# A change to a kernel

A Trainium2 kernel in raw Bass. Each change is traced through the code before it is run; then its result is given, and at the end why.

## The inputs

From the reference program:

~~~python
kernel_name = 'mk_vit_tower_d1_tok_img768_r4_7cfedf'
~~~

The reference program's inputs, by name, type and shape:

~~~text
x: float32 [64, 12, 224, 224]
L0_tok_channel_weights: float32 [12, 192]
L0_attn_w_qkv: float32 [192, 576]
L0_attn_w_proj: float32 [192, 192]
L0_attn_b_proj: float32 [192]
L0_ffn_router_w: float32 [8, 192]
L0_ffn_w1: float32 [8, 192, 768]
L0_ffn_b1: float32 [8, 768]
L0_ffn_w2: float32 [8, 768, 192]
L0_ffn_b2: float32 [8, 192]
~~~

## The kernel

This version passes the check below. Parts that the changes do not touch are left out, as marked.

~~~python
from contextlib import ExitStack
import numpy as np
import concourse.bass as bass
from concourse import mybir
ALU = mybir.AluOpType
ACT = mybir.ActivationFunctionType
F32 = mybir.dt.float32
BF16 = mybir.dt.bfloat16
I32 = mybir.dt.int32
U32 = mybir.dt.uint32
AX = mybir.AxisListType
B, C, IMG, PATCH = 64, 12, 224, 16
G = IMG // PATCH
NTOK = G * G
E = 192
HEADS, HD = 12, 16
NE, FF = 8, 768
EPS = 1e-5
IPS = 4
STEPS = B // IPS
TOK = NTOK // 2
NT = 2 * IPS
EIGHTH = PATCH * PATCH // 8
GROUPS = IPS * C // 16
NSUM = GROUPS * NTOK
U = C + 1
NF = U * (U + 1) // 2
FOFF = [sum(U - a for a in range(i)) for i in range(U)]
HV = HD + 1
NV = HEADS * HV
ATT = E + U
KA = (ATT + 1) // 2
KB = ATT - KA
RES = E + NE
ROW = E + NE + 1
T = 512
TP = T // 128
MC = FF // 128
KH = E // 2
KC = E - 128 + 1
FB = 5
TOKENS = B * NTOK
CAP = TOKENS + T
IDLE = NE * CAP
CHUNKS = 14
XSLOTS = 7
HALVES = 2
SUMS = NSUM // (CHUNKS * HALVES)
TILES_PER_STEP = 3
PRO = 4
WIDE = 2
MIDDLE = (STEPS - PRO + WIDE) * TILES_PER_STEP
TU = TP // 2
TAIL = 7
TILES = MIDDLE + TAIL * TILES_PER_STEP
# ... lines 56 to 60 left out
_C = {}
_W = 0
# ... lines 63 to 68 left out
CONSTS = _W
def constants():
    c = np.zeros((128, CONSTS), np.float32)
    def put(name, a, rows):
        o, w = _C[name]
        c[:rows, o:o + w] = np.asarray(a, np.float32).reshape(rows, w)
    put("ident", np.eye(128), 128)
    w = IPS * C
    put("mixinit", np.eye(w, 2 * w), w)
    put("spread", np.tile(np.eye(C), (1, IPS)), C)
    put("block", np.kron(np.eye(IPS), np.ones((C, C))), w)
    first = np.zeros((U, NF))
    second = np.zeros((U, NF))
    once = np.ones(NF)
    for i in range(U):
        for k in range(i, U):
            f = FOFF[i] + k - i
            first[i, f] = second[k, f] = 1
            if i == k:
                once[f] = 0.5
    put("self", np.concatenate([first * once, second], 1), U)
    put("selg", np.concatenate([first * once, second, second * once, first], 1), U)
    e00 = np.zeros((U, U))
    e00[0, 0] = 1
    put("e00", e00, U)
    wv = np.zeros((U, HEADS, HV))
    wv[0, :, HD] = 1
    put("wvinit", wv, U)
    put("iota", np.tile(np.arange(NE), (128, 1)), 128)
    put("base", np.tile(np.arange(NE) * CAP, (128, 1)), 128)
    t = np.arange(NT)
    put("ids", (t % IPS) * NTOK + (t // IPS) * TOK + np.arange(TOK)[:, None], TOK)
    put("tri", np.arange(TOK)[:, None] < np.where(np.arange(128) < TOK, np.arange(128), 0), TOK)
    pad = np.arange(TOKENS, TOKENS + T, dtype=np.int32).reshape(128, TP)
    return c, pad
STEP_ALONE = """S1 S2 P P S3 P P P P P P P P P P P S4 S5 P P P P S6.0 S6.1 S6.2 S6.3 S7.0 P P S7.1 S8.0 S8.1 S8.2 P S8.3 P
    S10 R V.0 V.1 V.2 P V.3 P P S11 P S9 Q0 Q1 P P Q2 P Q3""".split()
ORDER = [
    """S1 P P L J M2 S2 P N0 N1 N2 X0 M3 N3 P P X1 P S3 S4 P I M4 M5 P P Y N4 S5 N5""".split(),
    """M0 M1 M2 X0 S6.0 P S6.1 N0 N1 S6.2 P M3 X1 N2 P N3 P S6.3 S7.0 <A S7.1 P P S8.0 L M4 M5 J S8.1 P P P P""".split(),
    """M0 S8.2 S8.3 S10 R <A P <N4 <N5 <Y M1 M2 <I V.0 S11 N0 P X0 M3 V.1 S9 N1 V.2 N2 Q0 P V.3 X1 M4 Q1 Q2 P
       Q3 L P I P M5""".split(),
    """M0 <A <Y <N3 <N4 <N5 <J P P P M1""".split(),
]
LAST = """P S1 S2 S3 P P P P P P P P P S4 S5 P P P G0 S6.0 S6.1 S6.2 S6.3 S7.0 P S7.1 P G4 P P S8.0 S8.1 S8.2 S8.3 S10
    R V.0 V.1 V.2 P V.3 P P P S11 P G2 S9 Q0 P Q1 Q2 Q3 P G3 P P P P""".split()
TAIL_ORDER = [
    """N0 M2 X0 M3 X1 L J N1 M4 M5""".split(),
    """M0 M1 <N2 <Y M2 <N3 <N4 <N5 <I N0 N1 X0 M3 L X1 N2 J M4 I M5 <A N3 N4 N5""".split(),
    """M0 <Y <A M1 M2 X0 N0 M3 X1 N1 M4 M5 N2 L J A N3 N4 I N5 Y""".split(),
    """M0 M1""".split(),
]
PARTS = CHUNKS * HALVES
assert STEP_ALONE.count("P") == sum(o.count("P") for o in ORDER) == LAST.count("P") == PARTS
def vit_layer(nc, x, cw, w_qkv, w_proj, b_proj, router, w1, w2, b2, consts, padids, out):
    rows_d = nc.dram_tensor("rows_d", [IDLE + T, ROW], F32, kind="Internal").ap()
    b2_d = nc.dram_tensor("b2_d", [NE, 3, E], BF16, kind="Internal").ap()
    with ExitStack() as ctx:
        def sb(name, shape, dt=F32):
            return ctx.enter_context(nc.sbuf_tensor(name, shape, dt))
        def sem(name):
            return ctx.enter_context(nc.semaphore(name))
        ps = ctx.enter_context(nc.psum_tensor("ps", [128, 8, 512], F32))
# ... lines 132 to 140 left out
        b2s = sb("b2s", [NE, 3, E], BF16)
        pad = sb("pad", [128, TP, ROW])
        padi = sb("padi", [128, TP], I32)
        xbuf = sb("xbuf", [128, XSLOTS, HALVES, SUMS, EIGHTH])
# ... lines 145 to 177 left out
        sloti = sb("sloti", [TOK, 2 * NT], I32)
        rows = sb("rows", [TOK, NT, ROW])
        endi = sb("endi", [1, NE], I32)
        cons = sb("cons", [128, NE])
        pend = sb("pend", [128, NE])
        pmax = sb("pmax", [128, NE])
        pidx = sb("pidx", [128, NE], U32)
        pick = sb("pick", [128, 8])
        hotE = sb("hotE", [128, 3, NE])
        tmpE = sb("tmpE", [128, NE])
        seli = sb("seli", [1, 3, 2], I32)
        avail = sb("avail", [128, NE])
        xr = sb("xr", [128, 3, TP, ROW])
        w1a = sb("w1a", [128, 3, FF])
        w1b = sb("w1b", [KC, 3, FF])
        w2a = sb("w2a", [128, NE, MC, E])
        b2t = sb("b2t", [128, NE, E], BF16)
        xa = sb("xa", [128, 3, T])
        xb = sb("xb", [KC, 3, T])
        hid = sb("hid", [128, 3, T])
        ridx = sb("ridx", [128, 3, TP], I32)
        gmul = sb("gmul", [128, TP, NE])
        gate = sb("gate", [128, 3, TP])
        ys = sb("ys", [128, 3, TP, E])
        def part_of(t):
            flat = t.rearrange("p a b -> p (a b)") if len(t.shape) == 3 else t.rearrange("p a b c -> p (a b c)")
            used = [0]
            def view(rows, *dims):
                n = int(np.prod(dims))
                used[0] += n
                v = flat[0:rows, used[0] - n:used[0]]
                names = " ".join("abc"[:len(dims)])
                return v.rearrange(f"p ({names}) -> p {names}", **{k: d for k, d in zip("abc", dims)})
            return view
        in_hid, in_xr = part_of(hid[:]), part_of(xr[:])
        repeat = in_hid(IPS * C, IPS * C * 8)
        resT = in_hid(KH, 4, KA)
        qk = in_hid(HD, 2, HEADS, U)
        atmp = in_hid(NF, 2, NF)
        amat = in_hid(U, HEADS, U)
        afac = in_xr(NF, 2, 2 * NF).rearrange("p a (b f) -> p a b f", b=2)
        cws, cwc, rts = in_xr(C, E), in_xr(C, E), in_xr(NE, E)
        b2f = in_xr(NE, 2, E)
        gram, cwT, rtT = in_xr(C, C + IPS * C), in_xr(KH, 2, U), in_xr(KH, 2, NE)
        pos = prod[:].rearrange("p t c -> p (t c)")[:, 0:NT * NE]
        bmat = ys[0:U].rearrange("p a n e -> p (a n e)")[:, 0:HEADS * 2 * NF].rearrange("p (h f) -> p h f", h=HEADS)
        wqkv = w1a[0:KH].rearrange("p b f -> p (b f)")[:, 0:2 * 3 * E].rearrange("p (a f) -> p a f", a=2)
        def const(name, rows=128):
            o, w = _C[name]
            return cst[0:rows, o:o + w]
        d_cst, d_cw, d_w, d_b2, d_pad = sem("d_cst"), sem("d_cw"), sem("d_w"), sem("d_b2"), sem("d_pad")
        d_x = [sem(f"d_x{i}") for i in range(XSLOTS)]
        d_h1, d_scat, d_add = sem("d_h1"), sem("d_scat"), sem("d_add")
        d_rows = [sem(f"d_rows{i}") for i in range(3)]
        d_w1 = [sem(f"d_w1_{i}") for i in range(3)]
        d_w2 = sem("d_w2")
        SETUP = {
            "pool": ["zeros", "fills", "pad"],
            "dve": ["copies", "cwc", "router", "cwT", "rtT", "gram", "wide", "mix", "mixg", "b2", "amat"]
# ... lines 237 to 242 left out
        def given(engine, name, ins):
            ins.then_inc(s_set[engine], 1)
        def set_wait(eng, engine, name):
            eng.wait_ge(s_set[engine], SETUP[engine].index(name) + 1)
# ... lines 247 to 262 left out
        s_slots = sem("slots_ready")
        s_pick = sem("tile_picked")
        s_free = sem("adds_landed")
        s_idx = sem("row_numbers_kept")
        s_xt, s_xa, s_xd = sem("rows_turned"), sem("xT_by_act"), sem("xT_by_dve")
        s_h, s_hT = sem("hidden_ready"), sem("hidden_gelu")
        s_n, s_y, s_ys = sem("chunk_added"), sem("y_ready"), sem("y_scaled")
        s_gate = sem("gate_ready")
        s_avail = sem("lists_counted")
        s_waits = sem("waits_passed")
        s_ends = sem("list_ends_ready")
        NUMB, TURN, RESB = (1, 2, 0, 1), (2, 0, 1, 2), (0, 1, 2, 0)
        USES = ("M0", "M1", "M2", "X0", "M3", "X1", "M4", "M5")
        def bank(b, name):
            return 3 + (len(USES) * b + USES.index(name)) % 3
        in_tail = [False]
        at_end = [False]
        def groups(j):
            if isinstance(j, int):
                return TP if j < MIDDLE else TU
            return TU if in_tail[0] else TP
        def ybank(g, b, n):
            return 6 + n // 2 if g == TP else (0, 6, 7)[b % 3]
        def yout(g, b, n):
            return ps[:, ybank(g, b, n), (n % 2) * E:(n % 2 + 1) * E]
        def adds_before(j):
            if groups(j) == TP:
                return j * (16 * TP) + 16 * TP
            return (j - MIDDLE) * (16 * TU) + 16 * TP * (MIDDLE + 1)
        def factors(h):
            return ps[0:NF, 3 + h % FB, 0:4 * NF].rearrange("p (a b f) -> p b a f", a=2, b=2)
        now = [0, -1]
        def loads_to(ahead, each):
            return (now[0] + (now[1] + ahead) // TILES_PER_STEP) * each + each
        wv3 = const("wvinit", U).rearrange("p (h v) -> p h v", h=HEADS)
        outv = out[0:TOKENS].rearrange("(b h p) e -> b p h e", h=2, p=TOK)
        def tiles_do(eng, handlers, s=None, i=None, with_tiles=True, with_step=True, pooling=True, last=False):
            part = 0
            lists = [LAST if last else STEP_ALONE]
            if with_tiles:
                lists = TAIL_ORDER if at_end[0] else ORDER
            for b, names in enumerate(lists):
                for name in names:
                    before = name[0] == "<"
                    if name[before] in "LJMXNYAI":
                        if with_tiles and name[before] in handlers:
                            now[:] = [i, b - before]
                            handlers[name[before]](i * TILES_PER_STEP + b - before, (b - before) % 3,
                                                   *([int(name[before + 1:])] if name[before + 1:] else []))
                    elif name[0] == "P":
                        if with_step and pooling and "P" in handlers:
                            handlers["P"](s, part)
                        part += 1
                    elif with_step:
                        stage, quarter = (name.split(".") + [""])[0:2] if name[0] != "Q" else ("Q", name[1:])
                        if stage in handlers:
                            handlers[stage](s, *([int(quarter)] if quarter else []))
        def schedule(eng, handlers, before_tail=None):
            tiles_do(eng, handlers, s=0, with_tiles=False)
            with eng.Fori(1, PRO - 1) as s:
# ... lines 323 to 337 left out
        def after_first(s):
            return not isinstance(s, int) or s > 0
        def later(stage):
            return lambda s, *a: stage(s, *a) if after_first(s) else None
        def wait_first(eng, signal, value):
            eng.wait_ge(signal, value)
            eng.sem_inc(s_waits, 1)
        block = ctx.enter_context(nc.Block())
        @block.sync
        def _(sp):
            sp.dma_start(cst[:], consts).then_inc(d_cst, 16)
            def load_chunk(s, k):
                sp.dma_start(xbuf[:, k % XSLOTS].rearrange("p h n w -> p (h n w)"),
                             x[bass.ds(s * (CHUNKS * 128) + k * 128, 128)]).then_inc(d_x[k % XSLOTS], 16)
            weights = [
                (wqkv, w_qkv.rearrange("(h p) f -> p h f", p=KH)),
# ... lines 354 to 379 left out
            def P(s, p):
                k = p // HALVES + XSLOTS
                if p % HALVES == HALVES - 1 and (k < CHUNKS or steps_left[0]):
                    sp.wait_ge(s_pooled, s * PARTS + PARTS + p + 1)
                    load_chunk(s + 1 + k // CHUNKS, k % CHUNKS)
            def load_rows(j, buf, listed, first=False):
                wait_first(sp, s_pick, j + 1)
                row = sp.value_load(seli[0:1, buf, 1:2], min_val=0, max_val=IDLE)
                if not first:
                    wait_first(sp, s_xt, j * 2 - 2)
                    wait_first(sp, s_idx, j - 1)
                wait_first(sp, d_scat, listed * (32 * NT))
                sp.wait_ge(d_h1, listed * 32)
                g = groups(j)
                sp.dma_start(xr[:, buf, 0:g], rows_d[bass.ds(row, 128 * g)]
                             .rearrange("(p n) c -> p n c", n=g)).then_inc(d_rows[buf], 16)
            def load_w1(j, buf, first=False):
                e = sp.value_load(seli[0:1, buf, 0:1], min_val=0, max_val=NE - 1)
                if not first:
                    wait_first(sp, s_hT, j * MC - 2 * MC + 2)
                sp.dma_start(w1a[:, buf], w1[bass.ds(e, 1), 0:128]
                             .rearrange("b p f -> p (b f)")).then_inc(d_w1[buf], 16)
                sp.dma_start(w1b[:, buf], w1[bass.ds(e, 1), 128:128 + KC]
                             .rearrange("b p f -> p (b f)")).then_inc(d_w1[buf], 16)
            listed = [None]
            steps_left = [True]
            def L(j, b):
                load_rows(j + 2, (b + 2) % 3, listed[0])
            def J(j, b):
                load_w1(j + 2, (b + 2) % 3)
            def S10(s):
                if isinstance(s, int) and s < PRO - 1:
                    for e in range(s * NE // (PRO - 1), (s + 1) * NE // (PRO - 1)):
                        sp.dma_start(w2a[:, e].rearrange("p m f -> p (m f)"), w2[e]).then_inc(d_w2, 16)
                sp.wait_ge(s_h1, s * IPS + IPS)
                for hf in range(2):
                    sp.dma_start(outv[bass.ds(s * IPS, IPS), :, hf].rearrange("b p e -> p b e"),
                                 h1s[:, hf * IPS:(hf + 1) * IPS, 0:E]).then_inc(d_h1, 16)
            def G4(s):
                for j in range(2):
                    load_rows(j, j, PRO - 1, first=True)
                    load_w1(j, j, first=True)
# ... lines 422 to 432 left out
            for e in range(NE):
                end = sp.value_load(endi[0:1, e:e + 1], min_val=e * CAP,
                                    max_val=e * CAP + TOKENS)
                sp.dma_start(rows_d[bass.ds(end, T)].rearrange("(p n) c -> p n c", n=TP), pad[:]).then_inc(d_pad, 16)
            sp.wait_ge(d_pad, 32 + 16 * NE)
            listed[0] = STEPS
            at_end[0] = True
            for i in range(WIDE):
                tiles_do(sp, handlers, i=i + MIDDLE // TILES_PER_STEP - WIDE, with_step=False)
            in_tail[0] = True
            with sp.Fori(0, TAIL) as i:
                tiles_do(sp, handlers, i=i + MIDDLE // TILES_PER_STEP, with_step=False)
            in_tail[0] = at_end[0] = False
            sp.wait_ge(d_add, adds_before(TILES))
            for buf in range(3):
                loads = (TILES + 4 - buf) // 3
                sp.wait_ge(d_rows[buf], 16 * loads)
                sp.wait_ge(d_w1[buf], 32 * loads)
        @block.gpsimd
        def _(pool):
            pool.sem_inc(s_free, 2)
            given("pool", "zeros", nc.gpsimd.memset(pad[:], 0.0))
            nc.gpsimd.memset(phi[:, :, 0:1], 1.0)
            nc.gpsimd.memset(att[:, :, ATT - 1:ATT], 1.0)
            nc.gpsimd.memset(mask[:], 0.0)
            nc.gpsimd.memset(ones[:], 1.0)
            nc.gpsimd.memset(cwT[:, :, 0:1], 0.0)
            nc.gpsimd.memset(b2t[:], 0.0)
            given("pool", "fills", nc.gpsimd.memset(rstd1[:], 1.0))
            pool.wait_ge(d_w, 16 * 7)
            set_wait(pool, "pool", "zeros")
            given("pool", "pad", nc.gpsimd.tensor_copy(pad[:, :, ROW - 1:ROW].bitcast(I32), padi[:].unsqueeze(2)))
            def Q(s, q):
                if q == 0:
                    wait_first(pool, s_norm, s * 4 + 4)
                    wait_first(pool, s_slots, s + 1)
                for t in (2 * q, 2 * q + 1):
                    for k in range(2):
                        pool.indirect_dma_start(
                            rows_d, bass.IndirectOffsetOnAxis(ap=sloti[:, k * NT + t:k * NT + t + 1], axis=0),
                            rows[:, t, :], None).then_inc(d_scat, 16)
            def A(j, b):
                g = groups(j)
                pool.wait_ge(d_add, adds_before(j))
                pool.sem_inc(s_free, 1)
                pool.wait_ge(s_idx, j + 1)
                wait_first(pool, s_ys, j * TP + 2 * TP)
                for n in range(g):
                    pool.indirect_dma_start(
                        out, bass.IndirectOffsetOnAxis(ap=ridx[:, b, n:n + 1], axis=0),
                        ys[:, b, n, :], None, compute_op=ALU.add).then_inc(d_add, 16)
            def G0(s):
                wait_first(pool, d_pad, 32)
                for n in range(TP):
                    pool.indirect_dma_start(
                        out, bass.IndirectOffsetOnAxis(ap=padi[:, n:n + 1], axis=0),
                        pad[:, n, 0:E], None, compute_op=ALU.add).then_inc(d_add, 16)
            schedule(pool, {"Q": Q, "A": A, "G0": G0})
        @block.scalar
        def _(act):
# ... lines 493 to 506 left out
            def S3(s):
                act.wait_ge(s_g, s + 1)
                copy(gts[:].rearrange("p i f -> p (i f)"), ps[0:U, 0, 0:IPS * NF]).then_inc(s_gts, 1)
                act.wait_ge(s_phT, s + 1)
                copy(phiT[:].rearrange("p (a b) -> p a b", a=2), ps[0:NF, 1:3, 0:IPS * TOK]).then_inc(s_phTs, 1)
            def S4(s):
                act.wait_ge(s_gw, s + 1)
                copy(gws[:].rearrange("p (a b) v -> p a (b v)", a=2), ps[0:NF, 0:2, 0:2 * NV]).then_inc(s_gws, 1)
            def S5(s):
                act.wait_ge(s_u, s + 1)
                hh = HEADS // 2
                w = hh * IPS * HV
                copy(us[:, 0:hh].rearrange("p h i v -> p (h i v)"), ps[0:NF, 2, 0:w])
                copy(us[:, hh:HEADS].rearrange("p h i v -> p (h i v)"), ps[0:NF, 0, 0:w]).then_inc(s_us, 1)
            def S7(s, g):
                act.wait_ge(s_turn, s * 4 + 2 * g + 1)
                copy(attA[:, g * IPS * TOK:(g + 1) * IPS * TOK],
                     ps[0:KA, TURN[2 * g], 0:IPS * TOK]).then_inc(s_tA, 1)
            def S8(s, q):
                if q == 0:
                    if after_first(s):
                        act.wait_ge(d_h1, s * 32)
                act.wait_ge(s_res, s * 4 + q + 1)
                copy(h1s[:, 2 * q:2 * q + 2, :],
                     ps[0:TOK, RESB[q], 0:2 * RES].rearrange("p (a r) -> p a r", a=2)).then_inc(s_h1, 1)
            def V(s, q):
                if q == 0:
                    act.wait_ge(s_gap, s + 1)
                    nc.scalar.activation(th[:], gap[:], ACT.Tanh, scale=0.5).then_inc(s_th, 1)
                    if after_first(s):
                        act.wait_ge(d_scat, s * (32 * NT))
                for t in (2 * q, 2 * q + 1):
                    last = nc.scalar.activation(rows[:, t, 0:E], h1s[:, t, 0:E], ACT.Identity,
                                                bias=shift2[:, t:t + 1], scale=rstd2[:, t:t + 1])
                last.then_inc(s_norm, 1)
            def M(j, b, m):
                act.wait_ge(s_h, j * MC + m + 1)
                act.wait_ge(s_n, j * MC + m + 1)
                g = groups(j)
                nc.scalar.activation(hid[:, m % 3, 0:128 * g], ps[:, bank(b, f"M{m}"), 0:128 * g],
                                     ACT.Gelu).then_inc(s_hT, 1)
            def X(j, b, q):
                if q == 1:
                    return
                nb = (b + 1) % 3
                g = groups(j + 1)
                act.wait_ge(s_xt, j * 2 + 3)
                copy(xa[:, nb, 0:128 * g], ps[:, bank(b, "X0"), 0:128 * g]).then_inc(s_xa, 1)
            def Y(j, b):
                act.wait_ge(s_gate, j + 1)
                act.wait_ge(s_free, j + 1)
                g = groups(j)
                for i in range(g):
                    if i == 0 and g == TP:
                        act.wait_ge(s_y, j + 1)
                    elif i == g - 2:
                        act.wait_ge(s_n, j * MC + MC + 3)
                    nc.scalar.activation(ys[:, b, i, :], yout(g, b, i), ACT.Copy,
                                         scale=gate[:, b, i:i + 1]).then_inc(s_ys, TP // g)
            def G2(s):
                now[:] = [0, -1]
                X(-1, -1, 0)
            def G3(s):
                now[:] = [0, 0]
                M(0, 0, 0)
                M(0, 0, 1)
            set_wait(act, "pe", "bmat")
            given("act", "bmat", copy(bmat.rearrange("p (a b) f -> p a (b f)", b=2), ps[0:U, 0:6, 0:4 * NF]))
            for h in range(HEADS):
                set_wait(act, "pe", f"factors{h}")
                if h >= 2:
                    set_wait(act, "dve", f"score{h - 2}")
                given("act", f"factors{h}", copy(afac[:, h % 2], factors(h)[:, 1]))
                if h == 1:
                    S3(0)
                elif h == 7:
                    S4(0)
            schedule(act, {"S3": later(S3), "S4": later(S4), "S5": S5, "S7": S7, "S8": S8, "V": V, "M": M,
                           "X": X, "Y": Y, "G2": G2, "G3": G3})
        @block.tensor
        def _(pe):
            mm = nc.tensor.matmul
            ident = const("ident")
            pe.sem_inc(s_n, 3)
            def turn(dst, src):
                n = src.shape[0]
                return nc.tensor.transpose(dst, src, ident[0:n, 0:n])
            set_wait(pe, "dve", "router")
            for hf in range(2):
                cols = slice(hf * KH, (hf + 1) * KH)
                turn(ps[0:KH, 0, hf * C:(hf + 1) * C], cwc[:, cols])
                last = turn(ps[0:KH, 0, 64 + hf * NE:64 + (hf + 1) * NE], rts[:, cols])
            given("pe", "turned", last)
            set_wait(pe, "pool", "fills")
            set_wait(pe, "dve", "cwT")
            for hf in range(2):
                last = mm(ps[0:C, 2, 0:C], cwT[:, hf, 1:U], cwT[:, hf, 1:U], start=hf == 0, stop=hf == 1)
            given("pe", "gram", last)
            set_wait(pe, "dve", "gram")
# ... lines 606 to 642 left out
            def S1(s):
                pe.wait_ge(s_pooled, s * PARTS + PARTS)
                for hf in range(2):
                    for g in range(GROUPS):
                        o = g * NTOK + hf * TOK
                        last = mm(ps[0:TOK, 1, hf * 96:(hf + 1) * 96], red[:, o:o + TOK], mixg[:, g],
                                  start=g == 0, stop=g == GROUPS - 1)
                last.then_inc(s_mix, 1)
            def S3(s):
                pe.wait_ge(s_phi, s + 1)
                for i in range(IPS):
                    for hf in range(2):
                        t = hf * IPS + i
                        last = mm(ps[0:U, 0, i * NF:(i + 1) * NF], phi[:, t, 0:U], phi[:, t, :],
                                  start=hf == 0, stop=hf == 1)
                last.then_inc(s_g, 1)
                for t in range(NT):
                    last = turn(ps[0:NF, 1 + t // IPS, (t % IPS) * TOK:(t % IPS + 1) * TOK], phi[:, t, :])
                last.then_inc(s_phT, 1)
            def S4(s):
                pe.wait_ge(s_gts, s + 1)
                pe.wait_ge(s_phTs, s + 1)
                for i in range(IPS):
                    last = mm(ps[0:NF, i // 2, (i % 2) * NV:(i % 2 + 1) * NV], gts[:, i, :],
                              const("wvinit", U), start=True, stop=True)
                last.then_inc(s_gw, 1)
            def S5(s):
                pe.wait_ge(s_gws, s + 1)
                for h in range(HEADS):
                    w = IPS * HV
                    bank, o = (2, h) if h < HEADS // 2 else (0, h - HEADS // 2)
                    last = mm(ps[0:NF, bank, o * w:(o + 1) * w].rearrange("p (i v) -> p i v", i=IPS),
                              score[:, h, :], gws[:, :, h * HV:(h + 1) * HV], start=True, stop=True)
                last.then_inc(s_u, 1)
            def S6(s, q):
                if q == 0:
                    pe.wait_ge(s_us, s + 1)
                elif q == 3:
                    pe.wait_ge(s_att, s * 4 + 1)
                for t in (2 * q, 2 * q + 1):
                    last = mm(ps[0:TOK, NUMB[q], (t % 2) * NV:(t % 2 + 1) * NV],
                              phiT[:, t * TOK:(t + 1) * TOK], us[:, :, t % IPS, :], start=True, stop=True)
                    if t % 2:
                        last.then_inc(s_num, 1)
            def S7(s, g):
                for c in range(2):
                    k, w, o = 2 * g + c, (KA, KB)[c], (0, KA)[c]
                    pe.wait_ge(s_att, s * 4 + (2, 3, 4, 4)[k])
                    if k == 3:
                        pe.wait_ge(s_tA, s * 2 + 1)
                    for i in range(IPS):
                        last = turn(ps[0:w, TURN[k], i * TOK:(i + 1) * TOK], att[:, g * IPS + i, o:o + w])
                    last.then_inc(s_turn, 1)
            def S8(s, q):
                pe.wait_ge(s_tA, s * 2 + (1, 2, 2, 2)[q])
                pe.wait_ge(s_tB, s * 2 + (1, 1, 2, 2)[q])
                if q == 3:
                    pe.wait_ge(s_h1, s * 4 + 1)
                for t in (2 * q, 2 * q + 1):
                    o = ps[0:TOK, RESB[q], (t % 2) * RES:(t % 2 + 1) * RES]
                    mm(o, attA[:, t * TOK:(t + 1) * TOK], resA[:], start=True, stop=False)
                    last = mm(o, attB[:, t * TOK:(t + 1) * TOK], resB[:], start=False, stop=True)
                last.then_inc(s_res, 1)
            def S9(s):
                pe.wait_ge(s_mask, s + 1)
                w = (NT + 1) * NE
                mm(ps[:, 2, 0:w], tri[:], mask[:], start=True, stop=False)
                for k in range(1, NT + 1):
                    last = mm(ps[:, 2, k * NE:w], ones[0:TOK], mask[:, 0:w - k * NE], start=False, stop=k == NT)
                last.then_inc(s_rank, 1)
            def M(j, b, m):
                if m == 0:
                    pe.wait_ge(d_w1[b % 3], loads_to(0, 32))
                    pe.wait_ge(s_xa, j + 1)
                    pe.wait_ge(s_xd, j + 1)
                elif m == 4:
                    pe.wait_ge(s_xa, j + 2)
                else:
                    pe.wait_ge(s_hT, j * MC + {1: 1, 2: 2, 3: 4, 5: 6}[m])
                g = groups(j)
                cols = slice(m * 128, (m + 1) * 128)
                o = ps[:, bank(b, f"M{m}"), 0:128 * g]
                mm(o, w1a[:, b, cols], xa[:, b, 0:128 * g], start=True, stop=False)
                mm(o, w1b[:, b, cols], xb[:, b, 0:128 * g], start=False, stop=True).then_inc(s_h, 1)
            def X(j, b, q, first=False):
                nb = (b + 1) % 3
                if q == 0:
                    pe.wait_ge(d_rows[nb], loads_to(1, 16))
                if not first:
                    pe.wait_ge(s_hT, j * MC + (3, 5)[q])
                lo, hi = ((0, 128), (128, ROW - 1))[q]
                for n in range(groups(j + 1)):
                    last = turn(ps[0:hi - lo, bank(b, f"X{q}"), n * 128:(n + 1) * 128], xr[:, nb, n, lo:hi])
                last.then_inc(s_xt, 1)
            expert = {}
            def N(j, b, m):
                if m == 0:
                    expert[b % 3] = pe.value_load(seli[0:1, b % 3, 0:1], min_val=0, max_val=NE - 1)
                w = w2a[:, bass.ds(expert[b % 3], 1), m, :].rearrange("p a f -> p (a f)")
                pe.wait_ge(s_hT, j * MC + m + 3)
                g = groups(j)
                for n in range(g):
                    cols = slice(n * 128, (n + 1) * 128)
                    if m == 0 and n % 2 == 0:
                        pe.wait_ge(s_ys, j * TP + (n + 2 if g == TP else 0))
                        mm(ps[:, ybank(g, b, n), 0:2 * E].rearrange("p (a e) -> p a e", a=2), ones[:],
                           b2t[:, bass.ds(expert[b % 3], 1), :].to_broadcast([128, 2, E]), start=True, stop=False)
                    last = mm(yout(g, b, n), hid[:, m % 3, cols], w, start=False,
                              stop=m == MC - 1 and n % 2 == 1)
                    if m == MC - 1 and n == 1 and g == TP:
                        last.then_inc(s_y, 1)
                last.then_inc(s_n, 1)
            def G2(s):
                now[:] = [0, -1]
                X(-1, -1, 0, first=True)
                X(-1, -1, 1, first=True)
            def G3(s):
                pe.wait_ge(d_w2, 16 * NE)
                pe.wait_ge(d_b2, 32)
                now[:] = [0, 0]
                M(0, 0, 0)
                M(0, 0, 1)
            set_wait(pe, "dve", "amat")
            for h in range(HEADS):
                last = mm(ps[0:U, h // 2, (h % 2) * 2 * NF:(h % 2 + 1) * 2 * NF], amat[:, h, :],
                          const("self", U), start=True, stop=True)
            given("pe", "bmat", last)
# ... lines 770 to 788 left out
        def _(dve):
            V = nc.vector
# ... lines 791 to 793 left out
            def mark(ins, kind="step"):
                pos_[kind] += 1
                return ins.then_inc(own_sem[kind], 1)
            def own(i, kind="step", alone=False):
                wait = wait_first if alone else type(dve).wait_ge
                wait(dve, own_sem[kind], i * links[kind] + pos_[kind])
            def bc(ap, n):
                return ap.unsqueeze(len(ap.shape)).to_broadcast(list(ap.shape) + [n])
            def P(s, p, first=False):
                k, h = p // HALVES, p % HALVES
                if p == 0 and not first:
                    dve.wait_ge(s_mix, s + 1)
                if h == 0:
                    dve.wait_ge(d_x[k % XSLOTS], (s + 1) * (16 * CHUNKS // XSLOTS) + 16 * (k // XSLOTS) + 16)
                V.tensor_reduce(red[:, p * SUMS:(p + 1) * SUMS], xbuf[:, k % XSLOTS, h], AX.X,
                                ALU.add).then_inc(s_pooled, 1)
            n_set = [0]
            n_early = [0]
            def link(ins):
                n_set[0] += 1
                ins.then_inc(s_dvs, 1)
                dve.wait_ge(s_dvs, n_set[0])
            pooled = iter(range(PARTS))
            def pool_first(n):
                for _ in range(n):
                    P(-1, next(pooled), first=True)
            dve.wait_ge(d_cst, 16)
            V.tensor_copy(repeat.rearrange("p (k u) -> p k u", u=8),
                          const("ident", IPS * C)[:, 0:IPS * C].unsqueeze(2).to_broadcast([IPS * C, IPS * C, 8]))
            V.memset(xb[KC - 1:KC], 1.0)
            V.tensor_copy(base[:], const("base"))
            V.tensor_copy(cons[:], const("base"))
            V.tensor_copy(ids[:], const("ids", TOK))
            given("dve", "copies", V.tensor_copy(tri[:], const("tri", TOK)))
            dve.wait_ge(d_cw, 32)
            link(V.tensor_reduce(small[:, 0:1], cws[:], AX.X, ALU.add))
            link(V.tensor_scalar(small[:, 1:2], small[:, 0:1], -1.0 / E, None, ALU.mult))
            given("dve", "cwc", V.tensor_scalar(cwc[:], cws[:], small[:, 1:2], None, ALU.add))
            link(V.tensor_reduce(smallr[:, 0:1], rts[:], AX.X, ALU.add))
            link(V.tensor_scalar(smallr[:, 1:2], smallr[:, 0:1], -1.0 / E, None, ALU.mult))
            given("dve", "router", V.tensor_scalar(rts[:], rts[:], smallr[:, 1:2], None, ALU.add))
            pool_first(1)
            set_wait(dve, "pe", "turned")
            given("dve", "cwT", V.tensor_copy(cwT[:, :, 1:U], ps[0:KH, 0, 0:2 * C].rearrange("p (a c) -> p a c", a=2)))
            given("dve", "rtT", V.tensor_copy(rtT[:], ps[0:KH, 0, 64:64 + 2 * NE].rearrange("p (a c) -> p a c", a=2)))
            pool_first(1)
            set_wait(dve, "pe", "gram")
            given("dve", "gram", V.tensor_scalar(gram[:, 0:C], ps[0:C, 2, 0:C], 1.0 / E, None, ALU.mult))
            set_wait(dve, "pe", "wide")
            given("dve", "wide", V.tensor_copy(gram[:, C:C + IPS * C], ps[0:C, 2, 64:64 + IPS * C]))
# ... lines 844 to 857 left out
            def inverse_root(s, y, v):
                mark(V.tensor_scalar(y.bitcast(I32), v.bitcast(I32), -0.5, float(0x5f3759df), ALU.mult, ALU.add))
                own(s)
                for _ in range(3):
                    mark(V.tensor_tensor(newton[:, 0], y, y, ALU.mult))
                    own(s)
                    mark(V.scalar_tensor_tensor(out=newton[:, 1], in0=newton[:, 0], scalar=-0.5, in1=v,
                                                op0=ALU.mult, op1=ALU.mult))
                    own(s)
                    mark(V.scalar_tensor_tensor(out=y, in0=newton[:, 1], scalar=1.5, in1=y,
                                                op0=ALU.add, op1=ALU.mult))
                    own(s)
# ... lines 870 to 890 left out
            def S6(s, q):
                dve.wait_ge(s_num, s * 4 + q + 1)
                num = ps[0:TOK, NUMB[q], 0:2 * NV].rearrange("p (a h v) -> p a h v", a=2, h=HEADS)
                if q:
                    dve.wait_ge(s_att, s * 4 + q)
                mark(V.reciprocal(rden[:].unsqueeze(3), num[:, :, :, HD:HV]))
                own(s)
                V.tensor_tensor(att[:, 2 * q:2 * q + 2, 0:E].rearrange("p a (h d) -> p a h d", h=HEADS),
                                num[:, :, :, 0:HD], bc(rden[:], HD), ALU.mult).then_inc(s_att, 1)
            def S7(s, g):
                dve.wait_ge(s_turn, s * 4 + 2 * g + 2)
                V.tensor_copy(attB[:, g * IPS * TOK:(g + 1) * IPS * TOK],
                              ps[0:KB, TURN[2 * g + 1], 0:IPS * TOK]).then_inc(s_tB, 1)
            def S8(s, q):
                dve.wait_ge(s_h1, s * 4 + q + 1)
                for t in (2 * q, 2 * q + 1):
                    V.bn_stats(stats[:, t, :], h1s[:, t, 0:E])
                    last = V.max(top[:, t, :], h1s[:, t, E:RES])
                mark(last)
# ... lines 910 to 925 left out
            def R(s):
                inverse_root(s, rstd2[:], var2[:])
                V.scalar_tensor_tensor(out=shift2[:].unsqueeze(2), in0=mv[:, :, 0:1], scalar=-1.0,
                                       in1=rstd2[:].unsqueeze(2), op0=ALU.mult, op1=ALU.mult)
                V.tensor_tensor(gap[:], gap[:], rstd2[:], ALU.mult).then_inc(s_gap, 1)
# ... lines 931 to 960 left out
            def count_rows(n):
                V.tensor_copy(avail[:], base[:]).then_inc(s_avail, 1)
                wait_first(dve, s_avail, n)
            primed = []
            def S1(s):
                pos_["step"] = 0
                if primed:
                    count_rows(s - PRO + 2)
            def L(j, b):
                nb = (b + 2) % 3
                pos_["pick"] = 0
                def then(ins, alone=False):
                    mark(ins, "pick")
                    own(j + 2, "pick", alone)
# ... lines 975 to 977 left out
                V.tensor_copy(pick[:, 0:1], pidx[:, 0:1])
                then(V.tensor_scalar(pick[:, 1:2], pmax[:, 0:1], 0.0, None, ALU.is_le))
                then(V.tensor_scalar(hotE[:, nb], const("iota"), pick[:, 0:1], None, ALU.is_equal))
                then(V.tensor_tensor(tmpE[:], hotE[:, nb], cons[:], ALU.mult))
                V.tensor_reduce(pick[:, 2:3], tmpE[:], AX.X, ALU.add)
                then(V.scalar_tensor_tensor(out=cons[:], in0=hotE[:, nb], scalar=float(128 * groups(j + 2)), in1=cons[:],
                                            op0=ALU.mult, op1=ALU.add))
                then(V.tensor_scalar(pick[:, 3:4], pick[:, 2:3], -1.0, float(IDLE), ALU.mult, ALU.add))
                then(V.scalar_tensor_tensor(out=pick[:, 4:5], in0=pick[:, 3:4], scalar=pick[:, 1:2],
                                            in1=pick[:, 2:3], op0=ALU.mult, op1=ALU.add))
                V.tensor_copy(seli[0:1, nb, 0:1], pick[0:1, 0:1])
                V.tensor_copy(seli[0:1, nb, 1:2], pick[0:1, 4:5]).then_inc(s_pick, 1)
                assert pos_["pick"] == links["pick"], pos_
            def X(j, b, q, first=False):
                nb = (b + 1) % 3
                g = groups(j + 1)
                if q == 0:
                    dve.wait_ge(d_rows[nb], loads_to(1, 16))
                    if not first:
                        dve.wait_ge(s_gate, j + 1)
                    mark(V.tensor_tensor(gmul[:, 0:g], xr[:, nb, 0:g, E:E + NE],
                                         hotE[:, nb].unsqueeze(1).to_broadcast([128, g, NE]), ALU.mult), "gate")
                    pos_["gate"] = 1
                    own(j + 1, "gate")
                    V.tensor_reduce(gate[:, nb, 0:g], gmul[:, 0:g], AX.X, ALU.add).then_inc(s_gate, 1)
                else:
                    dve.wait_ge(s_xt, j * 2 + 4)
                    V.tensor_copy(xb[0:KC - 1, nb, 0:128 * g],
                                  ps[0:KC - 1, bank(b, "X1"), 0:128 * g]).then_inc(s_xd, 1)
            def I(j, b):
                nb = (b + 1) % 3
                dve.wait_ge(s_free, j + 2)
                g = groups(j + 1)
                V.tensor_copy(ridx[:, nb, 0:g].unsqueeze(2),
                              xr[:, nb, 0:g, ROW - 1:ROW].bitcast(I32)).then_inc(s_idx, 1)
            def G0(s):
                count_rows(1)
                L(-2, -2)
                L(-1, -1)
            def G2(s):
                now[:] = [0, -1]
                primed.append(True)
                X(-1, -1, 0, first=True)
                X(-1, -1, 1)
                I(-1, -1)
            def list_ends():
                V.tensor_copy(endi[:], base[0:1, :]).then_inc(s_ends, 1)
                count_rows(STEPS - PRO + 2)
# ... lines 1026 to 1033 left out
            for h in range(HEADS):
                if h in (2, 4, 6, 8, 10):
                    for _ in range(3 if h == 2 else 1):
                        P(0, n_early[0])
                        n_early[0] += 1
# ... lines 1039 to 1043 left out
            set_wait(dve, "dve", f"score{HEADS - 1}")
            given("dve", "score", V.tensor_scalar(score[0:1, :, 0:1], score[0:1, :, 0:1], 0.5, None, ALU.add))
            def P_left(s, p):
                if after_first(s) or p >= n_early[0]:
                    P(s, p)
            schedule(dve, {"P": P_left, "S1": later(S1), "S2": later(S2), "S6": S6, "S7": S7, "S8": S8, "S10": S10, "R": R,
                           "S11": S11, "S9": S9, "L": L, "X": X, "I": I, "G0": G0, "G2": G2},
                     before_tail=list_ends)
    return nc
_INS = ["x", "L0_tok_channel_weights", "L0_attn_w_qkv", "L0_attn_w_proj", "L0_attn_b_proj", "L0_ffn_router_w",
        "L0_ffn_w1", "L0_ffn_w2", "L0_ffn_b2"]
def kernel(**inputs):
    import concourse.bacc as bacc
    from concourse.bass_utils import run_bass_kernel_spmd as run
    nc = bacc.Bacc("TRN2", target_bir_lowering=False, num_devices=1)
    arrays, args = {}, []
    def give(name, a):
        arrays[name] = np.ascontiguousarray(a)
        args.append(nc.dram_tensor(name, arrays[name].shape, mybir.dt.from_np(arrays[name].dtype),
                                   kind="ExternalInput").ap())
    for name in _INS:
        a = np.asarray(inputs[name])
        if name == "L0_ffn_w1":
            a = np.concatenate([a, np.asarray(inputs["L0_ffn_b1"])[:, None]], 1)
        elif name == "L0_ffn_w2":
            a = a.reshape(NE, MC, 128, E).transpose(0, 2, 1, 3).reshape(NE, 128, MC * E)
        elif name == "x":
            a = a.reshape(STEPS, GROUPS, 16, G, 8, 2, G, PATCH).transpose(0, 2, 4, 1, 3, 6, 5, 7)
            a = a.reshape(STEPS, 128, CHUNKS, HALVES * SUMS * EIGHTH).transpose(0, 2, 1, 3)
            a = a.reshape(STEPS * CHUNKS * 128, HALVES * SUMS * EIGHTH)
        give(name, a)
    for name, a in zip(("consts", "padids"), constants()):
        give(name, a)
    args.append(nc.dram_tensor("result", (TOKENS + T, E), F32, kind="ExternalOutput").ap())
    vit_layer(nc, *args)
    got = run(nc, [arrays], core_ids=[0]).results[0]["result"]
    return got[:TOKENS].reshape(B, NTOK, E)
~~~

## The check

Each version is built for the chip and then run in the instruction-level simulator with its race detector on. The run must end, and the outputs must be finite and agree with the reference within bounds. A version can fail by a data race, a semaphore race, a deadlock, NaN or inf, wrong values, a read of memory that it has not written, or a refusal by the build. The simulator fills memory that was never written with NaN and refuses most reads of bytes that still belong to an earlier tile.

## Change 1, to the kernel above

~~~diff
--- before.py
+++ after.py
@@ -37,7 +37,8 @@
 TP = T // 128
 MC = FF // 128
 KH = E // 2
-KC = E - 128 + 1
+KC = E - 128
+W1W = FF + FF // 2 + MC
 FB = 5
 TOKENS = B * NTOK
 CAP = TOKENS + T
@@ -114,7 +115,7 @@
     R V.0 V.1 V.2 P V.3 P P P S11 P G2 S9 Q0 P Q1 Q2 Q3 P G3 P P P P""".split()
 TAIL_ORDER = [
     """N0 M2 X0 M3 X1 L J N1 M4 M5""".split(),
-    """M0 M1 <N2 <Y M2 <N3 <N4 <N5 <I N0 N1 X0 M3 L X1 N2 J M4 I M5 <A N3 N4 N5""".split(),
+    """M0 M1 <N2 <Y <N3 M2 <N4 <N5 <I N0 N1 X0 M3 L X1 N2 J M4 I M5 <A N3 N4 N5""".split(),
     """M0 <Y <A M1 M2 X0 N0 M3 X1 N1 M4 M5 N2 L J A N3 N4 I N5 Y""".split(),
     """M0 M1""".split(),
 ]
@@ -188,12 +189,11 @@
         seli = sb("seli", [1, 3, 2], I32)
         avail = sb("avail", [128, NE])
         xr = sb("xr", [128, 3, TP, ROW])
-        w1a = sb("w1a", [128, 3, FF])
-        w1b = sb("w1b", [KC, 3, FF])
+        w1r = sb("w1r", [128, 3, W1W])
         w2a = sb("w2a", [128, NE, MC, E])
         b2t = sb("b2t", [128, NE, E], BF16)
         xa = sb("xa", [128, 3, T])
-        xb = sb("xb", [KC, 3, T])
+        xb = sb("xb", [128, 3, T])
         hid = sb("hid", [128, 3, T])
         ridx = sb("ridx", [128, 3, TP], I32)
         gmul = sb("gmul", [128, TP, NE])
@@ -221,7 +221,7 @@
         gram, cwT, rtT = in_xr(C, C + IPS * C), in_xr(KH, 2, U), in_xr(KH, 2, NE)
         pos = prod[:].rearrange("p t c -> p (t c)")[:, 0:NT * NE]
         bmat = ys[0:U].rearrange("p a n e -> p (a n e)")[:, 0:HEADS * 2 * NF].rearrange("p (h f) -> p h f", h=HEADS)
-        wqkv = w1a[0:KH].rearrange("p b f -> p (b f)")[:, 0:2 * 3 * E].rearrange("p (a f) -> p a f", a=2)
+        wqkv = w1r[0:KH].rearrange("p b f -> p (b f)")[:, 0:2 * 3 * E].rearrange("p (a f) -> p a f", a=2)
         def const(name, rows=128):
             o, w = _C[name]
             return cst[0:rows, o:o + w]
@@ -272,7 +272,7 @@
         s_waits = sem("waits_passed")
         s_ends = sem("list_ends_ready")
         NUMB, TURN, RESB = (1, 2, 0, 1), (2, 0, 1, 2), (0, 1, 2, 0)
-        USES = ("M0", "M1", "M2", "X0", "M3", "X1", "M4", "M5")
+        USES = ("M0", "M1", "M2", "M3", "X0", "X1", "M4", "M5")
         def bank(b, name):
             return 3 + (len(USES) * b + USES.index(name)) % 3
         in_tail = [False]
@@ -397,9 +397,7 @@
                 e = sp.value_load(seli[0:1, buf, 0:1], min_val=0, max_val=NE - 1)
                 if not first:
                     wait_first(sp, s_hT, j * MC - 2 * MC + 2)
-                sp.dma_start(w1a[:, buf], w1[bass.ds(e, 1), 0:128]
-                             .rearrange("b p f -> p (b f)")).then_inc(d_w1[buf], 16)
-                sp.dma_start(w1b[:, buf], w1[bass.ds(e, 1), 128:128 + KC]
+                sp.dma_start(w1r[:, buf], w1[bass.ds(e, 1)]
                              .rearrange("b p f -> p (b f)")).then_inc(d_w1[buf], 16)
             listed = [None]
             steps_left = [True]
@@ -447,7 +445,7 @@
             for buf in range(3):
                 loads = (TILES + 4 - buf) // 3
                 sp.wait_ge(d_rows[buf], 16 * loads)
-                sp.wait_ge(d_w1[buf], 32 * loads)
+                sp.wait_ge(d_w1[buf], 16 * loads)
         @block.gpsimd
         def _(pool):
             pool.sem_inc(s_free, 2)
@@ -544,14 +542,15 @@
                 act.wait_ge(s_n, j * MC + m + 1)
                 g = groups(j)
                 nc.scalar.activation(hid[:, m % 3, 0:128 * g], ps[:, bank(b, f"M{m}"), 0:128 * g],
-                                     ACT.Gelu).then_inc(s_hT, 1)
+                                     ACT.Gelu, bias=w1r[:, b, W1W - MC + m:W1W - MC + m + 1]).then_inc(s_hT, 1)
             def X(j, b, q):
-                if q == 1:
-                    return
                 nb = (b + 1) % 3
                 g = groups(j + 1)
-                act.wait_ge(s_xt, j * 2 + 3)
-                copy(xa[:, nb, 0:128 * g], ps[:, bank(b, "X0"), 0:128 * g]).then_inc(s_xa, 1)
+                act.wait_ge(s_xt, j * 2 + q + 3)
+                if q == 0:
+                    copy(xa[:, nb, 0:128 * g], ps[:, bank(b, "X0"), 0:128 * g]).then_inc(s_xa, 1)
+                else:
+                    copy(xb[KC:128, nb, 0:128 * g], ps[KC:128, bank(b, "X1"), 0:128 * g]).then_inc(s_xa, 1)
             def Y(j, b):
                 act.wait_ge(s_gate, j + 1)
                 act.wait_ge(s_free, j + 1)
@@ -566,6 +565,7 @@
             def G2(s):
                 now[:] = [0, -1]
                 X(-1, -1, 0)
+                X(-1, -1, 1)
             def G3(s):
                 now[:] = [0, 0]
                 M(0, 0, 0)
@@ -711,28 +711,32 @@
                     last = mm(ps[:, 2, k * NE:w], ones[0:TOK], mask[:, 0:w - k * NE], start=False, stop=k == NT)
                 last.then_inc(s_rank, 1)
             def M(j, b, m):
-                if m == 0:
-                    pe.wait_ge(d_w1[b % 3], loads_to(0, 32))
-                    pe.wait_ge(s_xa, j + 1)
-                    pe.wait_ge(s_xd, j + 1)
-                elif m == 4:
-                    pe.wait_ge(s_xa, j + 2)
-                else:
-                    pe.wait_ge(s_hT, j * MC + {1: 1, 2: 2, 3: 4, 5: 6}[m])
+                if m % 2:
+                    return
                 g = groups(j)
-                cols = slice(m * 128, (m + 1) * 128)
-                o = ps[:, bank(b, f"M{m}"), 0:128 * g]
-                mm(o, w1a[:, b, cols], xa[:, b, 0:128 * g], start=True, stop=False)
-                mm(o, w1b[:, b, cols], xb[:, b, 0:128 * g], start=False, stop=True).then_inc(s_h, 1)
+                for c in (m, m + 1):
+                    if c == 0:
+                        pe.wait_ge(d_w1[b % 3], loads_to(0, 16))
+                        pe.wait_ge(s_xa, j * 2 + 2)
+                        pe.wait_ge(s_xd, j + 1)
+                    elif c == 5:
+                        pe.wait_ge(s_xa, j * 2 + 3)
+                    else:
+                        pe.wait_ge(s_hT, j * MC + {1: 1, 2: 2, 3: 3, 4: 6}[c])
+                    mm(ps[:, bank(b, f"M{c}"), 0:128 * g], w1r[:, b, c * 128:(c + 1) * 128], xa[:, b, 0:128 * g],
+                       start=True, stop=False)
+                for c in (m, m + 1):
+                    rows_of = slice(c % 2 * KC, (c % 2 + 1) * KC)
+                    mm(ps[:, bank(b, f"M{c}"), 0:128 * g], w1r[rows_of, b, FF + m * 64:FF + (m + 2) * 64],
+                       xb[rows_of, b, 0:128 * g], start=False, stop=True).then_inc(s_h, 1)
             def X(j, b, q, first=False):
                 nb = (b + 1) % 3
                 if q == 0:
                     pe.wait_ge(d_rows[nb], loads_to(1, 16))
                 if not first:
-                    pe.wait_ge(s_hT, j * MC + (3, 5)[q])
-                lo, hi = ((0, 128), (128, ROW - 1))[q]
+                    pe.wait_ge(s_hT, j * MC + (4, 5)[q])
                 for n in range(groups(j + 1)):
-                    last = turn(ps[0:hi - lo, bank(b, f"X{q}"), n * 128:(n + 1) * 128], xr[:, nb, n, lo:hi])
+                    last = turn(ps[:, bank(b, f"X{q}"), n * 128:(n + 1) * 128], xr[:, nb, n, q * KC:q * KC + 128])
                 last.then_inc(s_xt, 1)
             expert = {}
             def N(j, b, m):
@@ -820,7 +824,6 @@
             dve.wait_ge(d_cst, 16)
             V.tensor_copy(repeat.rearrange("p (k u) -> p k u", u=8),
                           const("ident", IPS * C)[:, 0:IPS * C].unsqueeze(2).to_broadcast([IPS * C, IPS * C, 8]))
-            V.memset(xb[KC - 1:KC], 1.0)
             V.tensor_copy(base[:], const("base"))
             V.tensor_copy(cons[:], const("base"))
             V.tensor_copy(ids[:], const("ids", TOK))
@@ -1001,9 +1004,8 @@
                     own(j + 1, "gate")
                     V.tensor_reduce(gate[:, nb, 0:g], gmul[:, 0:g], AX.X, ALU.add).then_inc(s_gate, 1)
                 else:
-                    dve.wait_ge(s_xt, j * 2 + 4)
-                    V.tensor_copy(xb[0:KC - 1, nb, 0:128 * g],
-                                  ps[0:KC - 1, bank(b, "X1"), 0:128 * g]).then_inc(s_xd, 1)
+                    dve.wait_ge(s_xa, j * 2 + 4)
+                    V.tensor_copy(xb[0:KC, nb, 0:128 * g], xb[KC:128, nb, 0:128 * g]).then_inc(s_xd, 1)
             def I(j, b):
                 nb = (b + 1) % 3
                 dve.wait_ge(s_free, j + 2)
@@ -1064,7 +1066,9 @@
     for name in _INS:
         a = np.asarray(inputs[name])
         if name == "L0_ffn_w1":
-            a = np.concatenate([a, np.asarray(inputs["L0_ffn_b1"])[:, None]], 1)
+            side = a[:, 128:].reshape(NE, KC, MC // 2, 2, 128).transpose(0, 3, 1, 2, 4).reshape(NE, 128, FF // 2)
+            bias = np.asarray(inputs["L0_ffn_b1"]).reshape(NE, MC, 128).transpose(0, 2, 1)
+            a = np.concatenate([a[:, 0:128], side, bias], 2)
         elif name == "L0_ffn_w2":
             a = a.reshape(NE, MC, 128, E).transpose(0, 2, 1, 3).reshape(NE, 128, MC * E)
         elif name == "x":
~~~

### Trace

1. The hunks, in the diff's order.
- KC goes from 65 to 64; W1W = 768+384+6 = 1158.
- TAIL_ORDER[1]: `<N3` now stands before `M2`.
- w1a and w1b merge into w1r [128,3,1158]; xb gets 128 partitions; the wqkv view moves to w1r.
- USES: M3 now precedes X0.
- SP: one w1 load per tile (+16), final wait 16*loads.
- ACT: Gelu takes a bias from w1r; X handles q=0 and q=1 and s_xa counts two per tile; G2 calls both.
- PE: M works in pairs with new waits; X0 waits +4; X1 transposes columns 64:192.
- DVE: the ones-row memset is gone; X1 copies xb to xb after s_xa.
- Host: w1 is packed as main, side and bias.

2. Shapes and layout. `side` is [8,64,3,2,128] transposed to [8,2,64,3,128], then [8,128,384]. Partition (c%2)*64+k, columns 128*(c//2), hold feature 128+k of chunk c. The PE reads rows `c % 2 * KC` and columns `FF + m * 64 : FF + (m + 2) * 64`: for m=4 these are 1024:1152, pair 2. This matches. The bias is at 1152+m, partition p = b1[m*128+p], which is hidden unit p of chunk m on that output partition. Gelu(x+bias) equals the old ones-row form. The DMA shape is [128,1158] on both sides. Per partition w1a+w1b took 18432 bytes and w1r takes 13896; xb stays 6144, so space shrinks.

3. Who writes xb? X1 transposes xr columns 64:192 into ps partitions 0:128; partitions 64:128 hold features 128..191. ACT writes xb[64:128] from ps[64:128]; DVE copies that to xb[0:64]. Both halves are written before use: `pe.wait_ge(s_xa, j * 2 + 2)` and `s_xd, j + 1`. Row 64 of the old layout (ones) has no reader now. Partition starts are 64 and 0 with 64 rows, one input only, so no A instruction for the VectorE hang rule. ScalarE and VectorE may both reach SBUF, and ScalarE may read PSUM.

4. s_xa values. G2 gives 1 and 2 (waits s_xt 1 and 2). Tile j gives 2j+3 and 2j+4. M0 of tile j wants 2j+2, X1 of j-1: right. DVE waits `j * 2 + 4`, X1 of j: right. For j=-1 that is 2.

5. Bank rotation: each use reuses the bank three uses back. b=0: M0 3, M1 4, M2 5, M3 3, X0 4, X1 5, M4 3, M5 4; b=1 starts at 5, b=2 at 4, and 24 uses return to 3. The old constants look odd: M1 waits s_hT 6j+1. Does that mean M0's own Gelu, a deadlock now that M0's s_h comes after the wait for c=1? N0 waits `j * MC + m + 3` in passing code although M0 is the first Gelu of the tile, and old X0 (reusing M0) waited 6j+3. So s_hT starts at 2, in left-out ACT lines. Then Gelu m of j is 6j+m+3, and 6j+1 is M4 of j-1. No self-wait.

6. New waits against that: M1 after M4(j-1) = 6j+1; M2 after M5(j-1) = 6j+2; M3 after M0 = 6j+3; X0 after M1 = 6j+4; X1 after M2 = 6j+5; M4 after M3 = 6j+6; M5 after X0 = s_xa 2j+3; M0 after X1(j-1) = 2j+2. All eight fit. G2: bank(-1,X0)=5, bank(-1,X1)=3, M0 then takes 3 after s_xa 2.

7. Deadlock in the pairs. Gelu m waits `s_n, j*MC+m+1`; s_n starts at 3, so Gelu 0,1,2 need N3,N4,N5 of j-1, and Gelu 3,4,5 need N0,N1,N2 of j. Hence on PE: the M0 pair needs N1(j-1), the M2 pair N3(j-1), X0 N4(j-1), X1 N5(j-1), the M4 pair N0(j).
- ORDER[3] then [0]: M0 pair, N3,N4,N5, then M2 pair, N0,N1,N2, X0, N3, X1, M4 pair. N3 needs Gelu 3; ACT runs M2, X0, M3, all ready. Good.
- ORDER[1]: N4,N5 of tile 0 came in list 0; M0 pair, M2 pair, X0, N0, N1, X1, N2, N3, M4 pair. ACT reaches M0 after Y and S5; PE issued S5 and N5 earlier. Good.
- ORDER[2]: M0 pair needs Gelu 4 of tile 1, the M4 of list 1. Then N4,N5, M2 pair, N0, X0, N1, N2, X1, M4 pair. N3(1) came in list 1. Good.

8. The tail. List 0: N0, M2 pair, X0, X1, N1, M4 pair; list 2 ended with N3,N4,N5 before M0 of list 3. ACT's M5(0) needs N2(0), which comes only in list 1 after the M0 pair of tile 1. That pair waits X1(0) and Gelu 4(0), both before M5 on ACT, with N1 done: no cycle. Then N2, N3, M2 pair: c=2 wants Gelu 5(0), given N2; c=3 wants Gelu 0(1), given N3. The old order would have cycled here; the moved `<N3` closes it. N4,N5 follow, so ACT M1, Y, M2 run. List 2: N2..N5 of tile 1 precede M0; M2 pair, X0, N0, X1, N1, M4 pair hold. The last M0 of tile 29+ needs only Gelu 4 before it; ACT's M1 there needs N4, done. The WIDE tiles use the same lists.

9. Correction to step 8: the tile number "29+" was not computed. MIDDLE = (16-4+2)*3 = 42, TILES = 63, so that M0 is tile 63; the argument is unchanged.

10. w1r hazards. Does the bias read outlive the buffer? The load of tile j waits s_hT 6j-10 = all Gelus through tile j-3, the buffer's last tile; they have finished both bias and matmul. Before the first Gelu, the data is ordered by DMA, `d_w1` on PE, s_h, ACT. d_w1 counts: one DMA of 16 per tile, loads_to(0,16) gives 16 at G3 and 16*(i+1) at turn i; the end wait matches. wqkv spans 1152 columns, inside buffer 0 (1158), formerly buffers 0 and 1; its refill is at G4, as before.

11. xb and xa overwrite. ACT writes xb[64:128,nb] for j+1 after s_xt; PE's matmuls of j-2 precede those transposes, and the Trainium skill (TensorE page) states MATMULs complete in program order. DVE's read for tile j-2 was awaited by PE through s_xd. DVE's write follows s_xa, hence the same chain.

12. PSUM. The K=64 matmuls use row tiles 0 and 64 and may overlap. The Trainium skill (PSUM page) warns against different row tiles in one bank; here they target M{m} and M{m+1}, different banks (3/4, 5/3, 3/4 for b=0). Start flags are per bank, so the second start does not clear the first group. s_h increments come in order. X1's bank is read by ACT only, since DVE no longer touches it, and M0 waits for that read.

13. Left out in part: schedule and the ACT prologue. The initial 2 of s_hT follows from the consistent old waits. The riskiest access is the c=3 wait inside the M2 pair in the tail; `<N3 M2` closes it. No fault was found; the forecast is a pass.

Verdict before the run: it passes the check (chance of passing: 88 in 100).

### Result

The version passed the check. It also gave the right result on a Trainium2 chip.

## Why change 1 passed

A near version failed with a data race:

~~~text
PsumBankConflict: PSUM bank conflict (core 0): DVE READ(ps) and the earlier Activation READ(ps) both use PSUM bank 3, partitions 64-95, and nothing orders them: the earlier instruction is Activation instruction #101 and engine DVE is only synchronized with Activation instructions through #91.
Prior Instruction I-2209 : ACT TensorCopy wait:S[rows_turned]>=2 out=[dt.float32@xb_set+98304:[[1536, 64], [1, 512]]] in=[dt.float32@ps_set+263680:[[4096, 64], [1, 512]]]  update:S[xT_by_act]++1
Current Instruction I-6497 : DVE TensorCopy wait:S[rows_turned]>=2 out=[dt.float32@xb_set:[[1536, 64], [1, 512]]] in=[dt.float32@ps_set+263680:[[4096, 64], [1, 512]]]  update:S[xT_by_dve]++1
~~~

From that version to this one:

~~~diff
--- before.py
+++ after.py
@@ -116,5 +116,5 @@
 TAIL_ORDER = [
     """N0 M2 X0 M3 X1 L J N1 M4 M5""".split(),
-    """M0 M1 <N2 <Y M2 <N3 <N4 <N5 <I N0 N1 X0 M3 L X1 N2 J M4 I M5 <A N3 N4 N5""".split(),
+    """M0 M1 <N2 <Y <N3 M2 <N4 <N5 <I N0 N1 X0 M3 L X1 N2 J M4 I M5 <A N3 N4 N5""".split(),
     """M0 <Y <A M1 M2 X0 N0 M3 X1 N1 M4 M5 N2 L J A N3 N4 I N5 Y""".split(),
     """M0 M1""".split(),
@@ -1005,6 +1005,6 @@
                     V.tensor_reduce(gate[:, nb, 0:g], gmul[:, 0:g], AX.X, ALU.add).then_inc(s_gate, 1)
                 else:
-                    dve.wait_ge(s_xt, j * 2 + 4)
-                    V.tensor_copy(xb[0:KC, nb, 0:128 * g], ps[KC:128, bank(b, "X1"), 0:128 * g]).then_inc(s_xd, 1)
+                    dve.wait_ge(s_xa, j * 2 + 4)
+                    V.tensor_copy(xb[0:KC, nb, 0:128 * g], xb[KC:128, nb, 0:128 * g]).then_inc(s_xd, 1)
             def I(j, b):
                 nb = (b + 1) % 3
~~~

The easiest place to break is the turned second half of the rows, which sits in one PSUM bank (`bank(b, "X1")`, partitions 64 to 127) and must end up in both halves of `xb`. This version lets only ACT read that bank: it copies `ps[KC:128]` to `xb[KC:128]` and increments `s_xa`. DVE does `dve.wait_ge(s_xa, j * 2 + 4)` and then copies `xb[KC:128]` to `xb[0:KC]` inside SBUF, so it never touches PSUM there.

In the near version DVE waited on `s_xt` and read the same `ps[KC:128]`. The message names the pair: I-2209 on ACT and I-6497 on DVE, both waiting `S[rows_turned]>=2` and both reading bank 3. That is `G2`, where `j` is -1 and `bank(-1, "X1")` is 3; nothing orders the two reads. The PSUM page states the rule: two engines may not access one bank and quadrant at once, reads against reads included. The kernel before the change was safe because ACT's `X` returned on `q == 1`, leaving DVE as the only reader.

Reuse of the bank stays ordered, since the next `M0` pair waits `s_xa` at `j * 2 + 2`, the previous tile's ACT copy.

The trace in hindsight. The forecast was right. Step 12 holds the deciding fact, "X1's bank is read by ACT only", with step 4's count for the DVE wait.

Step 8 is false in "tile 29+" (it is tile 63, as step 9 says) and in "needs only Gelu 4 before it": that `M0` pair also waits `d_w1`, `s_xa` at 2j+2 and `s_xd` at j+1. Step 10 is false in "16*(i+1) at turn i" for the `M0` of the fourth list, where `now[1]` is 3 and `loads_to(0, 16)` gives 16*(i+2).

Step 5's starting value of 2 for `s_hT` was inferred from the printed waits; the lines that set it are left out. The pass settles the doubts about deadlock in the tail and about unwritten rows of `xb`.

To carry over. When a change adds a second engine that consumes one PSUM bank, check that the two accesses are ordered even if both only read; waiting on the same producer semaphore does not order them.
